# A change to a kernel

A Trainium2 kernel in raw Bass. Each change is traced through the code before it is run; then its result is given, and at the end why.

## The inputs

From the reference program:

~~~python
kernel_name = 'mk_gnn_resnorm_d1_gnn_r8_74b01e'
_drawn_inputs = setup_inputs
def setup_inputs(seed: int=0):
    np.random.seed(seed)
    _w = jnp.asarray
    def _rec_inputs():
        import jax
        import jax.numpy as jnp
        _gk = jax.random.key(seed)
        x = -8.776e-05 + 1 * jax.random.normal(jax.random.fold_in(_gk, 1), (6250, 256), jnp.float32)
        src = jax.random.randint(jax.random.fold_in(_gk, 2), (100000,), 0, 6250, jnp.int32)
        dst = jax.random.randint(jax.random.fold_in(_gk, 3), (100000,), 0, 6250, jnp.int32)
        _o = jnp.argsort(dst, stable=True)
        src = src[_o]
        dst = dst[_o]
        edge_type_16 = jax.random.randint(jax.random.fold_in(_gk, 12), (100000,), 0, 16, jnp.int32)
        edge_weight1 = jax.random.uniform(jax.random.fold_in(_gk, 13), (100000, 1), jnp.float32, 0.0, 0.999998)
        return (x, src, dst, edge_type_16, edge_weight1)
    x, src, dst, edge_type_16, edge_weight1 = _rec_inputs()
    def _L0_gnn_setup():
        import jax, jax.numpy as jnp
        import numpy as np
        N_NODES = 2500
        N_EDGES = 40000
        NUM_RELS = 16
        IN_FEAT = 256
        OUT_FEAT = 256
        key = jax.random.key(seed)
        k_h, k_w, k_n, k_s, k_d, k_r = jax.random.split(key, 6)
        h = jax.random.normal(k_h, (N_NODES, IN_FEAT), dtype=jnp.float32)
        weight = jax.random.normal(k_w, (NUM_RELS, IN_FEAT, OUT_FEAT), dtype=jnp.float32)
        norm = jax.random.uniform(k_n, (N_EDGES, 1), dtype=jnp.float32)
        src = jax.random.randint(k_s, (N_EDGES,), 0, N_NODES, dtype=jnp.int32)
        dst = jax.random.randint(k_d, (N_EDGES,), 0, N_NODES, dtype=jnp.int32)
        rel_type = jax.random.randint(k_r, (N_EDGES,), 0, NUM_RELS, dtype=jnp.int32)
        return {'h': h, 'weight': weight, 'norm': norm, 'src': src, 'dst': dst, 'rel_type': rel_type}
    _L0_gnn_all = _L0_gnn_setup()
    _L0_gnn_in = {k: v for k, v in _L0_gnn_all.items() if k in ('weight',)}
    del _L0_gnn_all
    return {'x': x, 'src': src, 'dst': dst, 'edge_type_16': edge_type_16, 'edge_weight1': edge_weight1, 'L0_gnn_weight': _L0_gnn_in['weight']}
def setup_inputs(seed=0):
    import zlib
    import numpy as np
    out = dict(_drawn_inputs(seed))
    spreads = {}
    factors = {}
    for name, (base, spread) in spreads.items():
        noise = np.random.default_rng([zlib.crc32(name.encode()), seed]).standard_normal(out[name].shape)
        drawn = base * np.exp(spread * noise) if base else spread * noise
        out[name] = jnp.asarray(drawn.astype(out[name].dtype))
    for name, factor in factors.items():
        out[name] = (out[name] * factor).astype(out[name].dtype)
    return out
~~~

## The kernel

This version passes the check below.

~~~python
import concourse.bass as bass
from concourse import mybir
from contextlib import ExitStack
P = 128
EPS = 1e-5
def resnorm_gnn(nc, x_rows, x_cols, weight, src_lanes, rel_lanes, dst_lanes, norm_lanes,
                dst_groups, out):
    f32, f32r, i32 = mybir.dt.float32, mybir.dt.float32r, mybir.dt.int32
    ALU, ACT, AX = mybir.AluOpType, mybir.ActivationFunctionType, mybir.AxisListType
    NODES, F = out.shape
    RELS = 2 * weight.shape[0]
    TILES = x_rows.shape[0] // P
    HALVES = F // P
    PAIRS = RELS // 2
    CHUNKS = src_lanes.shape[1]
    GROUP = 8
    HALF_GROUP = GROUP // 2
    GROUPS = CHUNKS // GROUP
    SLOTS = 2 * GROUP
    ROW = RELS * F
    LAST = NODES - (TILES - 1) * P
    assert TILES % 2 == 1 and GROUPS % 2 == 0
    table = nc.dram_tensor("table", [TILES * P * RELS, F], f32).ap()
    range_dram = nc.dram_tensor("range_dram", [GROUPS, 2], i32).ap()
    table_tiles = table.rearrange("(t p r) f -> t p (r f)", p=P, r=RELS)
    xc = x_cols.rearrange("(h p) n -> p h n", p=P)
    ctx = ExitStack()
    with ctx:
        def sb(name, shape, dt):
            return ctx.enter_context(nc.sbuf_tensor(name, shape, dt))
        def sem(name):
            return ctx.enter_context(nc.semaphore(name))
        stage = sb("stage", [P, 2, ROW], f32)
        w_raw = stage[:, :, :].rearrange("p a (k h n) -> p (a k) h n", h=HALVES, n=2 * F)
        rows = stage[:, :, :].rearrange("p a (s f) -> p (a s) f", f=F)
        w_split = sb("w_split", [P, 2, PAIRS, HALVES, 2 * F], f32r)
        msg = w_split[:, :, :, :, :].rearrange("p a k h (two f) -> p a (k h two) f", two=2)
        onehot = sb("onehot", [P, GROUP, P], f32r)
        x_raw = sb("x_raw", [P, 2, HALVES, P], f32)
        x_split = sb("x_split", [P, 2, 2, HALVES, P], f32r)
        acc = sb("acc", [P, TILES, F], f32)
        src_sb = sb("src_sb", [P, CHUNKS], i32)
        rel_sb = sb("rel_sb", [P, CHUNKS], i32)
        row_sb = sb("row_sb", [P, CHUNKS], i32)
        dst_sb = sb("dst_sb", [P, CHUNKS], i32)
        dst_f = sb("dst_f", [P, CHUNKS], f32)
        norm_sb = sb("norm_sb", [P, CHUNKS], f32)
        dst_rel = sb("dst_rel", [P, GROUP], f32)
        row_now = sb("row_now", [P, SLOTS], i32)
        lane = sb("lane", [P, P], f32)
        tile_base = sb("tile_base", [P, TILES], f32)
        dst_g = sb("dst_g", [GROUPS, GROUP * P], i32)
        span = sb("span", [GROUPS, 2], i32)
        span_tile = sb("span_tile", [GROUPS, 2], i32)
        ranges = sb("ranges", [1, 2 * GROUPS], i32)
        stats = sb("stats", [P, TILES, 6], f32)
        mean_var = sb("mean_var", [P, TILES, 2], f32)
        std = sb("std", [P, TILES], f32)
        rstd = sb("rstd", [P, TILES], f32)
        shift = sb("shift", [P, TILES], f32)
        eps = sb("eps", [P, 1], f32)
        bank = [ctx.enter_context(nc.psum_tensor(f"bank{k}", [P, 2 * F], f32)) for k in range(PAIRS)]
        w_in = [sem(f"w_in{k}") for k in range(PAIRS)]
        x_in = [sem("x_in0"), sem("x_in1")]
        w_hi_done, w_lo_done = sem("w_hi_done"), sem("w_lo_done")
        x_hi_done, x_lo_done = sem("x_hi_done"), sem("x_lo_done")
        bank_done = sem("bank_done")
        evac_act, evac_dve = sem("evac_act"), sem("evac_dve")
        stored = [sem("stored0"), sem("stored1")]
        edges_in, acc_in = sem("edges_in"), sem("acc_in")
        consts, span_done, span_out, ranges_in = sem("consts"), sem("span_done"), sem("span_out"), sem("ranges_in")
        rows_named, row_now_done = sem("rows_named"), sem("row_now_done")
        gathered = [sem(f"gathered{s}") for s in range(SLOTS)]
        pool_passed = sem("pool_passed")
        hi_done, lo_done = sem("hi_done"), sem("lo_done")
        dst_rel_done = sem("dst_rel_done")
        onehot_first, onehot_more = sem("onehot_first"), sem("onehot_more")
        sum_first, sum_more = sem("sum_first"), sem("sum_more")
        acc_done, stats_done, std_done, rstd_done = sem("acc_done"), sem("stats_done"), sem("std_done"), sem("rstd_done")
        norm_dve, norm_act = sem("norm_dve"), sem("norm_act")
        out_done = sem("out_done")
        block = ctx.enter_context(nc.Block())
        def col(t, i, n=1):
            return t[:, bass.ds(i, n)]
        @block.sync
        def _(sp):
            def load_x(n, b):
                sp.dma_start(x_raw[:, b], xc[:, :, bass.ds(n * P, P)]).then_inc(x_in[b], 16)
            def store(n, b):
                sp.wait_ge(evac_act, (PAIRS // 2) * (n + 1))
                sp.wait_ge(evac_dve, (PAIRS // 2) * (n + 1))
                sp.dma_start(table_tiles[bass.ds(n, 1)].rearrange("a p n -> (a p) n"),
                             stage[:, b]).then_inc(stored[b], 16)
            load_x(0, 0)
            for k in range(PAIRS):
                sp.dma_start(w_raw[:, k].rearrange("p h n -> p (h n)"), weight[k]).then_inc(w_in[k], 16)
                if k == 0:
                    load_x(1, 1)
            sp.dma_start(acc[:, :, :], x_rows.rearrange("(t p) f -> p t f", p=P)).then_inc(acc_in, 16)
            sp.wait_ge(x_lo_done, 1)
            load_x(2, 0)
            store(0, 0)
            with sp.Fori(0, TILES // 2 - 1) as i:
                for b in (1, 0):
                    n = 2 * i + 2 - b
                    sp.wait_ge(x_lo_done, n + 1)
                    load_x(n + 2, b)
                    store(n, b)
            for n, b in ((TILES - 2, 1), (TILES - 1, 0)):
                store(n, b)
            sp.wait_ge(span_done, 4)
            sp.dma_start(range_dram[:, :], span_tile[:, :]).then_inc(span_out, 16)
            sp.wait_ge(span_out, 16)
            sp.dma_start(ranges[:, :], range_dram.rearrange("g two -> (g two)").rearrange("(a n) -> a n", a=1)).then_inc(ranges_in, 16)
            BATCH = 8
            for t0 in range(0, TILES - 1, BATCH):
                t1 = t0 + BATCH
                sp.wait_ge(norm_dve, (t1 + 1) // 2)
                sp.wait_ge(norm_act, t1 // 2)
                sp.dma_start(out[t0 * P:t1 * P, :].rearrange("(t p) f -> p t f", p=P),
                             acc[:, t0:t1, :]).then_inc(out_done, 16)
            sp.wait_ge(norm_dve, TILES // 2 + 1)
            sp.dma_start(out[(TILES - 1) * P:NODES, :], acc[0:LAST, TILES - 1, :]).then_inc(out_done, 16)
            sp.wait_ge(out_done, 16 * ((TILES - 1) // BATCH + 1))
        @block.gpsimd
        def _(pool):
            pool.iota(lane[:, :], pattern=[[1, P]], base=0, channel_multiplier=0,
                      allow_small_or_imprecise_dtypes=True).then_inc(consts, 1)
            pool.iota(tile_base[:, :], pattern=[[P, TILES]], base=0, channel_multiplier=0,
                      allow_small_or_imprecise_dtypes=True).then_inc(consts, 1)
            pool.memset(eps[:, :], EPS).then_inc(consts, 1)
            def gather(g, b, first):
                pool.wait_ge(row_now_done, g + 1)
                pool.sem_inc(pool_passed, 1)
                for j in range(GROUP):
                    s = b * GROUP + j
                    if not first and j % HALF_GROUP == 0:
                        pool.wait_ge(lo_done, GROUP * (g - 2) + j + HALF_GROUP)
                        pool.sem_inc(pool_passed, 1)
                    pool.indirect_dma_start(
                        out=rows[:, s, :], out_offset=None, in_=table[:, :],
                        in_offset=bass.IndirectOffsetOnAxis(ap=row_now[:, s:s + 1], axis=0),
                    ).then_inc(gathered[s], 16)
            pool.wait_ge(stored[0], 16 * (TILES // 2 + 1))
            pool.wait_ge(stored[1], 16 * (TILES // 2))
            gather(0, 0, True)
            gather(1, 1, True)
            with pool.Fori(1, GROUPS // 2) as i:
                gather(2 * i, 0, False)
                gather(2 * i + 1, 1, False)
        @block.scalar
        def _(act):
            for dst_t, src_t in ((src_sb, src_lanes), (rel_sb, rel_lanes), (dst_sb, dst_lanes), (norm_sb, norm_lanes)):
                act.dma_start(dst_t[:, :], src_t[:, :]).then_inc(edges_in, 16)
            act.dma_start(dst_g[:, :], dst_groups[:, :]).then_inc(edges_in, 16)
            for k in range(PAIRS):
                act.wait_ge(w_in[k], 16)
                nc.scalar.activation(w_split[:, 0, k], w_raw[:, k], ACT.Copy).then_inc(w_hi_done, 1)
            def evacuate(n, b, uses):
                if uses is not None:
                    act.wait_ge(stored[b], 16 * uses)
                for k in range(0, PAIRS, 2):
                    act.wait_ge(bank_done, PAIRS * n + k + 1)
                    nc.scalar.activation(stage[:, b, k * 2 * F:(k + 1) * 2 * F], bank[k][:, :],
                                         ACT.Copy).then_inc(evac_act, 1)
            act.wait_ge(w_lo_done, PAIRS)
            evacuate(0, 0, None)
            evacuate(1, 1, None)
            evacuate(2, 0, 1)
            with act.Fori(1, TILES // 2) as i:
                evacuate(2 * i + 1, 1, i)
                evacuate(2 * i + 2, 0, i + 1)
            def name_rows(g, b):
                act.copy(row_now[:, b * GROUP:(b + 1) * GROUP], col(row_sb, g * GROUP, GROUP)).then_inc(row_now_done, 1)
            act.wait_ge(rows_named, 1)
            name_rows(0, 0)
            name_rows(1, 1)
            def scale(g, b, uses, more, first=False):
                if not first:
                    act.wait_ge(onehot_first, g)
                for j in range(GROUP):
                    s = b * GROUP + j
                    act.wait_ge(gathered[s], 16 * (uses + 1))
                    nc.scalar.activation(msg[:, 0, s, :], rows[:, s, :], ACT.Copy,
                                         scale=col(norm_sb, g * GROUP + j)).then_inc(hi_done, 1)
                if more:
                    name_rows(g + 2, b)
            scale(0, 0, 0, True, first=True)
            scale(1, 1, 0, True)
            with act.Fori(1, GROUPS // 2 - 1) as i:
                scale(2 * i, 0, i, True)
                scale(2 * i + 1, 1, i, True)
            scale(GROUPS - 2, 0, GROUPS // 2 - 1, False)
            scale(GROUPS - 1, 1, GROUPS // 2 - 1, False)
            act.wait_ge(stats_done, 2 * TILES)
            nc.scalar.activation(std[:, :], mean_var[:, :, 1], ACT.Sqrt, bias=eps[:, 0:1]).then_inc(std_done, 1)
            act.wait_ge(rstd_done, 2)
            for t in range(1, TILES, 2):
                nc.scalar.activation(acc[:, t, :], acc[:, t, :], ACT.Identity, bias=shift[:, t:t + 1],
                                     scale=rstd[:, t:t + 1]).then_inc(norm_act, 1)
        @block.vector
        def _(dve):
            def split_x(n, b, uses):
                dve.wait_ge(x_in[b], 16 * (uses + 1))
                nc.vector.tensor_copy(x_split[:, b, 0], x_raw[:, b]).then_inc(x_hi_done, 1)
                dve.wait_ge(x_hi_done, n + 1)
                nc.vector.tensor_tensor(x_split[:, b, 1], x_raw[:, b], x_split[:, b, 0].bitcast(f32),
                                        ALU.subtract).then_inc(x_lo_done, 1)
            def evacuate(n, b, uses):
                if uses is not None:
                    dve.wait_ge(stored[b], 16 * uses)
                for k in range(1, PAIRS, 2):
                    dve.wait_ge(bank_done, PAIRS * n + k + 1)
                    nc.vector.tensor_copy(stage[:, b, k * 2 * F:(k + 1) * 2 * F],
                                          bank[k][:, :]).then_inc(evac_dve, 1)
            split_x(0, 0, 0)
            for k in range(PAIRS):
                dve.wait_ge(w_hi_done, k + 1)
                nc.vector.tensor_tensor(w_split[:, 1, k], w_raw[:, k], w_split[:, 0, k].bitcast(f32),
                                        ALU.subtract).then_inc(w_lo_done, 1)
            split_x(1, 1, 0)
            dve.wait_ge(w_lo_done, PAIRS)
            evacuate(0, 0, None)
            dve.wait_ge(edges_in, 16 * 5)
            nc.vector.scalar_tensor_tensor(out=row_sb[:, :], in0=src_sb[:, :], scalar=float(RELS),
                                           in1=rel_sb[:, :], op0=ALU.mult, op1=ALU.add).then_inc(rows_named, 1)
            nc.vector.tensor_copy(dst_f[:, :], dst_sb[:, :]).then_inc(consts, 1)
            nc.vector.tensor_reduce(span[:, 0:1], dst_g[:, :], AX.X, ALU.min).then_inc(span_done, 1)
            nc.vector.tensor_reduce(span[:, 1:2], dst_g[:, :], AX.X, ALU.max).then_inc(span_done, 1)
            dve.wait_ge(span_done, 2)
            nc.vector.tensor_single_scalar(span_tile[:, :], span[:, :], P.bit_length() - 1,
                                           ALU.arith_shift_right).then_inc(span_done, 2)
            def tile_step(n, b, i, uses):
                dve.wait_ge(bank_done, PAIRS * n)
                split_x(n + 1, 1 - b, i + 1)
                evacuate(n, b, uses)
            tile_step(1, 1, 0, None)
            tile_step(2, 0, 0, 1)
            with dve.Fori(1, TILES // 2 - 1) as i:
                tile_step(2 * i + 1, 1, i, i)
                tile_step(2 * i + 2, 0, i, i + 1)
            n = TILES - 2
            dve.wait_ge(bank_done, PAIRS * n)
            split_x(n + 1, 0, TILES // 2)
            evacuate(n, 1, TILES // 2 - 1)
            evacuate(n + 1, 0, TILES // 2)
            more = dve.alloc_register("dve_more")
            dve.reg_mov(more, 0)
            rel_count = dve.alloc_register("dve_rel_count")
            dve.reg_mov(rel_count, 0)
            def open_tile(g, t, opened):
                nc.vector.tensor_scalar(dst_rel[:, :], col(dst_f, g * GROUP, GROUP), col(tile_base, t),
                                        None, ALU.subtract).then_inc(dst_rel_done, 1)
                dve.reg_add(rel_count, rel_count, 1)
                dve.wait_ge(dst_rel_done, dve.snap(rel_count))
                nc.vector.tensor_tensor(onehot[:, :, :],
                                        lane[:, :].rearrange("p (a n) -> p a n", a=1).to_broadcast([P, GROUP, P]),
                                        dst_rel[:, :].rearrange("p (g a) -> p g a", a=1).to_broadcast([P, GROUP, P]),
                                        ALU.is_equal).then_inc(opened, 1)
            def add_tile(g, b, t):
                nc.vector.tensor_tensor(acc[:, bass.ds(t, 1), :].rearrange("p a f -> p (a f)"),
                                        acc[:, bass.ds(t, 1), :].rearrange("p a f -> p (a f)"),
                                        bank[b][:, 0:F], ALU.add).then_inc(acc_done, 1)
            def group(g, b):
                lo = dve.value_load(ranges[0:1, bass.ds(2 * g, 1)], min_val=0, max_val=TILES - 1)
                hi = dve.value_load(ranges[0:1, bass.ds(2 * g + 1, 1)], min_val=0, max_val=TILES - 1)
                open_tile(g, lo, onehot_first)
                for j in range(GROUP):
                    s = b * GROUP + j
                    dve.wait_ge(hi_done, GROUP * g + j + 1)
                    nc.vector.scalar_tensor_tensor(out=msg[:, 1, s, :], in0=rows[:, s, :],
                                                   scalar=col(norm_sb, g * GROUP + j),
                                                   in1=msg[:, 0, s, :].bitcast(f32),
                                                   op0=ALU.mult, op1=ALU.subtract).then_inc(lo_done, 1)
                dve.wait_ge(sum_first, g + 1)
                add_tile(g, b, lo)
                with dve.If(lo < hi):
                    with dve.Fori(lo + 1, hi + 1) as t:
                        open_tile(g, t, onehot_more)
                        dve.reg_add(more, more, 1)
                        dve.wait_ge(sum_more, dve.snap(more))
                        add_tile(g, b, t)
            dve.wait_ge(consts, 4)
            dve.wait_ge(acc_in, 16)
            dve.wait_ge(ranges_in, 16)
            with dve.Fori(0, GROUPS // 2) as i:
                group(2 * i, 0)
                group(2 * i + 1, 1)
            dve.wait_ge(acc_done, dve.snap(more) + GROUPS)
            for t in range(TILES):
                nc.vector.bn_stats(stats[:, t, :], acc[:, t, :]).then_inc(stats_done, 1)
            dve.wait_ge(stats_done, TILES)
            for t in range(TILES):
                nc.vector.bn_aggr(mean_var[:, t, :], stats[:, t, :]).then_inc(stats_done, 1)
            dve.wait_ge(std_done, 1)
            nc.vector.reciprocal(rstd[:, :], std[:, :]).then_inc(rstd_done, 1)
            dve.wait_ge(rstd_done, 1)
            nc.vector.scalar_tensor_tensor(out=shift[:, :], in0=mean_var[:, :, 0], scalar=-1.0,
                                           in1=rstd[:, :], op0=ALU.mult, op1=ALU.mult).then_inc(rstd_done, 1)
            for t in range(0, TILES, 2):
                nc.vector.tensor_scalar(acc[:, t, :], acc[:, t, :], mean_var[:, t, 0:1], rstd[:, t:t + 1],
                                        ALU.subtract, ALU.mult).then_inc(norm_dve, 1)
        @block.tensor
        def _(pe):
            PARTS = ((0, 0), (0, 1), (1, 0))
            def transform(n, b, first):
                pe.wait_ge(x_lo_done, n + 1)
                for k in range(PAIRS):
                    if first:
                        pe.wait_ge(w_lo_done, k + 1)
                    else:
                        evac = evac_dve if k % 2 else evac_act
                        pe.wait_ge(evac, (PAIRS // 2) * (n - 1) + k // 2 + 1)
                    steps = [(a, c, h) for a, c in PARTS for h in range(HALVES)]
                    for m, (a, c, h) in enumerate(steps):
                        last = nc.tensor.matmul(bank[k][:, :], x_split[:, b, a, h], w_split[:, c, k, h],
                                                start=m == 0, stop=m == len(steps) - 1)
                    last.then_inc(bank_done, 1)
            transform(0, 0, True)
            with pe.Fori(0, TILES // 2) as i:
                transform(2 * i + 1, 1, False)
                transform(2 * i + 2, 0, False)
            more = pe.alloc_register("pe_more")
            pe.reg_mov(more, 0)
            def sum_chunk(b, j, last_inc):
                s = b * GROUP + j
                for a in range(2):
                    last = nc.tensor.matmul(bank[b][:, 0:F], onehot[:, j, :], msg[:, a, s, :],
                                            start=j == 0 and a == 0, stop=j == GROUP - 1 and a == 1)
                if j == GROUP - 1:
                    last.then_inc(last_inc, 1)
            def group(g, b):
                lo = pe.value_load(ranges[0:1, bass.ds(2 * g, 1)], min_val=0, max_val=TILES - 1)
                hi = pe.value_load(ranges[0:1, bass.ds(2 * g + 1, 1)], min_val=0, max_val=TILES - 1)
                pe.wait_ge(onehot_first, g + 1)
                for j in range(GROUP):
                    pe.wait_ge(lo_done, GROUP * g + j + 1)
                    sum_chunk(b, j, sum_first)
                with pe.If(lo < hi):
                    with pe.Fori(lo + 1, hi + 1):
                        pe.reg_add(more, more, 1)
                        pe.wait_ge(onehot_more, pe.snap(more))
                        for j in range(GROUP):
                            sum_chunk(b, j, sum_more)
            pe.wait_ge(evac_act, (PAIRS // 2) * TILES)
            pe.wait_ge(evac_dve, (PAIRS // 2) * TILES)
            pe.wait_ge(ranges_in, 16)
            with pe.Fori(0, GROUPS // 2) as i:
                group(2 * i, 0)
                group(2 * i + 1, 1)
def kernel(x, src, dst, edge_type_16, edge_weight1, L0_gnn_weight):
    import numpy as np
    import concourse.bacc as bacc
    from concourse.bass_utils import run_bass_kernel_spmd
    x, w = np.asarray(x), np.asarray(L0_gnn_weight)
    nodes, feats = x.shape
    rels = w.shape[0]
    edges = np.asarray(src).shape[0]
    tiles = -(-nodes // P)
    group = 8
    chunks = -(-edges // (P * 2 * group)) * 2 * group
    x_rows = np.concatenate([x, np.zeros((tiles * P - nodes, feats), x.dtype)])
    def padded(a, fill):
        a = np.asarray(a).reshape(-1)
        return np.concatenate([a, np.full(chunks * P - edges, fill, a.dtype)])
    def lanes(a):
        return np.ascontiguousarray(a.reshape(chunks, P).T)
    dst_flat = padded(dst, nodes - 1)
    arrays = {
        "x_rows": x_rows,
        "x_cols": np.ascontiguousarray(x_rows.T),
        "weight": np.ascontiguousarray(w.reshape(rels // 2, 2, feats // P, P, feats).transpose(0, 3, 2, 1, 4))
                    .reshape(rels // 2, P, -1),
        "src_lanes": lanes(padded(src, 0)),
        "rel_lanes": lanes(padded(edge_type_16, 0)),
        "dst_lanes": lanes(dst_flat),
        "norm_lanes": lanes(padded(edge_weight1, 0)),
        "dst_groups": dst_flat.reshape(chunks // group, group * P),
    }
    nc = bacc.Bacc("TRN2", target_bir_lowering=False, num_devices=1)
    args = [nc.dram_tensor(n, a.shape, mybir.dt.from_np(a.dtype), kind="ExternalInput").ap()
            for n, a in arrays.items()]
    out = nc.dram_tensor("out", (nodes, feats), mybir.dt.float32, kind="ExternalOutput").ap()
    resnorm_gnn(nc, *args, out)
    result = run_bass_kernel_spmd(nc, [arrays], core_ids=[0])
    return result.results[0]["out"]
~~~

## The check

Each version is built for the chip and then run in the instruction-level simulator with its race detector on. The run must end, and the outputs must be finite and agree with the reference within bounds. A version can fail by a data race, a semaphore race, a deadlock, NaN or inf, wrong values, a read of memory that it has not written, or a refusal by the build. The simulator fills memory that was never written with NaN and refuses most reads of bytes that still belong to an earlier tile.

## Change 1, to the kernel above

~~~diff
--- before.py
+++ after.py
@@ -3,13 +3,13 @@
 from contextlib import ExitStack
 P = 128
 EPS = 1e-5
-def resnorm_gnn(nc, x_rows, x_cols, weight, src_lanes, rel_lanes, dst_lanes, norm_lanes,
+def resnorm_gnn(nc, x_cols, weight, src_lanes, rel_lanes, dst_lanes, norm_lanes,
                 dst_groups, out):
     f32, f32r, i32 = mybir.dt.float32, mybir.dt.float32r, mybir.dt.int32
     ALU, ACT, AX = mybir.AluOpType, mybir.ActivationFunctionType, mybir.AxisListType
     NODES, F = out.shape
     RELS = 2 * weight.shape[0]
-    TILES = x_rows.shape[0] // P
+    TILES = x_cols.shape[1] // P
     HALVES = F // P
     PAIRS = RELS // 2
     CHUNKS = src_lanes.shape[1]
@@ -17,11 +17,14 @@
     HALF_GROUP = GROUP // 2
     GROUPS = CHUNKS // GROUP
     SLOTS = 2 * GROUP
+    BATCH = 4
+    BATCHES = TILES // BATCH
     ROW = RELS * F
     LAST = NODES - (TILES - 1) * P
-    assert TILES % 2 == 1 and GROUPS % 2 == 0
+    assert TILES % (2 * BATCH) == 1 and GROUPS % 2 == 0
     table = nc.dram_tensor("table", [TILES * P * RELS, F], f32).ap()
-    range_dram = nc.dram_tensor("range_dram", [GROUPS, 2], i32).ap()
+    first_dram = nc.dram_tensor("first_dram", [GROUPS, 1], i32).ap()
+    further_dram = nc.dram_tensor("further_dram", [GROUPS, 1], i32).ap()
     table_tiles = table.rearrange("(t p r) f -> t p (r f)", p=P, r=RELS)
     xc = x_cols.rearrange("(h p) n -> p h n", p=P)
     ctx = ExitStack()
@@ -38,28 +41,32 @@
         onehot = sb("onehot", [P, GROUP, P], f32r)
         x_raw = sb("x_raw", [P, 2, HALVES, P], f32)
         x_split = sb("x_split", [P, 2, 2, HALVES, P], f32r)
-        acc = sb("acc", [P, TILES, F], f32)
+        acc = sb("acc", [P, HALVES, (TILES + 1) * P], f32)
         src_sb = sb("src_sb", [P, CHUNKS], i32)
         rel_sb = sb("rel_sb", [P, CHUNKS], i32)
         row_sb = sb("row_sb", [P, CHUNKS], i32)
         dst_sb = sb("dst_sb", [P, CHUNKS], i32)
-        dst_f = sb("dst_f", [P, CHUNKS], f32)
+        dst_off = sb("dst_off", [P, CHUNKS], f32)
         norm_sb = sb("norm_sb", [P, CHUNKS], f32)
         dst_rel = sb("dst_rel", [P, GROUP], f32)
         row_now = sb("row_now", [P, SLOTS], i32)
         lane = sb("lane", [P, P], f32)
-        tile_base = sb("tile_base", [P, TILES], f32)
+        window_base = sb("window_base", [P, TILES], f32)
+        ident = sb("ident", [P, P], f32)
+        first_all = sb("first_all", [P, GROUPS], i32)
         dst_g = sb("dst_g", [GROUPS, GROUP * P], i32)
-        span = sb("span", [GROUPS, 2], i32)
-        span_tile = sb("span_tile", [GROUPS, 2], i32)
-        ranges = sb("ranges", [1, 2 * GROUPS], i32)
-        stats = sb("stats", [P, TILES, 6], f32)
-        mean_var = sb("mean_var", [P, TILES, 2], f32)
-        std = sb("std", [P, TILES], f32)
-        rstd = sb("rstd", [P, TILES], f32)
-        shift = sb("shift", [P, TILES], f32)
+        span = sb("span", [GROUPS, 3], i32)
+        further_col = sb("further_col", [GROUPS, 1], i32)
+        further = sb("further", [1, GROUPS], i32)
+        stats = sb("stats", [P, 2, BATCH, 6], f32)
+        mean_var = sb("mean_var", [P, 2, BATCH, 2], f32)
+        std = sb("std", [P, 2, BATCH], f32)
+        rstd = sb("rstd", [P, 2, BATCH], f32)
+        shift = sb("shift", [P, 2, BATCH], f32)
+        out_sb = rows[:, 0:2 * BATCH, :]
         eps = sb("eps", [P, 1], f32)
-        bank = [ctx.enter_context(nc.psum_tensor(f"bank{k}", [P, 2 * F], f32)) for k in range(PAIRS)]
+        psum = ctx.enter_context(nc.psum_tensor("psum", [P, PAIRS, 2 * F], f32))
+        bank = [psum[:, k, :] for k in range(PAIRS)]
         w_in = [sem(f"w_in{k}") for k in range(PAIRS)]
         x_in = [sem("x_in0"), sem("x_in1")]
         w_hi_done, w_lo_done = sem("w_hi_done"), sem("w_lo_done")
@@ -69,6 +76,7 @@
         stored = [sem("stored0"), sem("stored1")]
         edges_in, acc_in = sem("edges_in"), sem("acc_in")
         consts, span_done, span_out, ranges_in = sem("consts"), sem("span_done"), sem("span_out"), sem("ranges_in")
+        ident_zero, acc_tail, dst_off_done = sem("ident_zero"), sem("acc_tail"), sem("dst_off_done")
         rows_named, row_now_done = sem("rows_named"), sem("row_now_done")
         gathered = [sem(f"gathered{s}") for s in range(SLOTS)]
         pool_passed = sem("pool_passed")
@@ -76,9 +84,12 @@
         dst_rel_done = sem("dst_rel_done")
         onehot_first, onehot_more = sem("onehot_first"), sem("onehot_more")
         sum_first, sum_more = sem("sum_first"), sem("sum_more")
-        acc_done, stats_done, std_done, rstd_done = sem("acc_done"), sem("stats_done"), sem("std_done"), sem("rstd_done")
+        all_added = sem("all_added")
+        acc_done, turned = sem("acc_done"), sem("turned")
+        stats_done, aggr_done, std_done, rstd_done = sem("stats_done"), sem("aggr_done"), sem("std_done"), sem("rstd_done")
+        shift_done, stats_seen = sem("shift_done"), sem("stats_seen")
         norm_dve, norm_act = sem("norm_dve"), sem("norm_act")
-        out_done = sem("out_done")
+        out_done = [sem("out_done0"), sem("out_done1")]
         block = ctx.enter_context(nc.Block())
         def col(t, i, n=1):
             return t[:, bass.ds(i, n)]
@@ -96,7 +107,7 @@
                 sp.dma_start(w_raw[:, k].rearrange("p h n -> p (h n)"), weight[k]).then_inc(w_in[k], 16)
                 if k == 0:
                     load_x(1, 1)
-            sp.dma_start(acc[:, :, :], x_rows.rearrange("(t p) f -> p t f", p=P)).then_inc(acc_in, 16)
+            sp.dma_start(acc[:, :, 0:TILES * P], xc).then_inc(acc_in, 16)
             sp.wait_ge(x_lo_done, 1)
             load_x(2, 0)
             store(0, 0)
@@ -109,26 +120,35 @@
             for n, b in ((TILES - 2, 1), (TILES - 1, 0)):
                 store(n, b)
             sp.wait_ge(span_done, 4)
-            sp.dma_start(range_dram[:, :], span_tile[:, :]).then_inc(span_out, 16)
-            sp.wait_ge(span_out, 16)
-            sp.dma_start(ranges[:, :], range_dram.rearrange("g two -> (g two)").rearrange("(a n) -> a n", a=1)).then_inc(ranges_in, 16)
-            BATCH = 8
-            for t0 in range(0, TILES - 1, BATCH):
-                t1 = t0 + BATCH
-                sp.wait_ge(norm_dve, (t1 + 1) // 2)
-                sp.wait_ge(norm_act, t1 // 2)
-                sp.dma_start(out[t0 * P:t1 * P, :].rearrange("(t p) f -> p t f", p=P),
-                             acc[:, t0:t1, :]).then_inc(out_done, 16)
-            sp.wait_ge(norm_dve, TILES // 2 + 1)
-            sp.dma_start(out[(TILES - 1) * P:NODES, :], acc[0:LAST, TILES - 1, :]).then_inc(out_done, 16)
-            sp.wait_ge(out_done, 16 * ((TILES - 1) // BATCH + 1))
+            sp.dma_start(first_dram[:, :], span[:, 0:1]).then_inc(span_out, 16)
+            sp.dma_start(further_dram[:, :], further_col[:, :]).then_inc(span_out, 16)
+            sp.wait_ge(span_out, 32)
+            sp.dma_start(first_all[:, :], first_dram.rearrange("g a -> a g").to_broadcast([P, GROUPS])).then_inc(ranges_in, 16)
+            sp.dma_start(further[:, :], further_dram.rearrange("g a -> a g")).then_inc(ranges_in, 16)
+            def store_out(q, b):
+                sp.wait_ge(norm_dve, (BATCH // 2) * (q + 1))
+                sp.wait_ge(norm_act, (BATCH // 2) * (q + 1))
+                sp.dma_start(out[bass.ds(q * BATCH * P, BATCH * P), :].rearrange("(t p) f -> p t f", p=P),
+                             out_sb[:, b * BATCH:(b + 1) * BATCH, :]).then_inc(out_done[b], 16)
+            with sp.Fori(0, BATCHES // 2) as i:
+                store_out(2 * i, 0)
+                store_out(2 * i + 1, 1)
+            sp.wait_ge(norm_dve, (BATCH // 2) * BATCHES + 1)
+            sp.dma_start(out[(TILES - 1) * P:NODES, :], out_sb[0:LAST, 0, :]).then_inc(out_done[0], 16)
+            sp.wait_ge(out_done[0], 16 * (BATCHES // 2 + 1))
+            sp.wait_ge(out_done[1], 16 * (BATCHES // 2))
         @block.gpsimd
         def _(pool):
             pool.iota(lane[:, :], pattern=[[1, P]], base=0, channel_multiplier=0,
                       allow_small_or_imprecise_dtypes=True).then_inc(consts, 1)
-            pool.iota(tile_base[:, :], pattern=[[P, TILES]], base=0, channel_multiplier=0,
+            pool.iota(window_base[:, :], pattern=[[P, TILES]], base=0, channel_multiplier=0,
                       allow_small_or_imprecise_dtypes=True).then_inc(consts, 1)
             pool.memset(eps[:, :], EPS).then_inc(consts, 1)
+            pool.memset(acc[:, :, TILES * P:], 0.0).then_inc(acc_tail, 1)
+            pool.memset(ident[:, :], 0.0).then_inc(ident_zero, 1)
+            pool.wait_ge(ident_zero, 1)
+            pool.affine_select(out=ident[:, :], in_=ident[:, :], compare_op=ALU.not_equal, fill=1.0, base=0,
+                               pattern=[[-1, P]], channel_multiplier=1).then_inc(consts, 1)
             def gather(g, b, first):
                 pool.wait_ge(row_now_done, g + 1)
                 pool.sem_inc(pool_passed, 1)
@@ -161,7 +181,7 @@
                     act.wait_ge(stored[b], 16 * uses)
                 for k in range(0, PAIRS, 2):
                     act.wait_ge(bank_done, PAIRS * n + k + 1)
-                    nc.scalar.activation(stage[:, b, k * 2 * F:(k + 1) * 2 * F], bank[k][:, :],
+                    nc.scalar.activation(stage[:, b, k * 2 * F:(k + 1) * 2 * F], bank[k],
                                          ACT.Copy).then_inc(evac_act, 1)
             act.wait_ge(w_lo_done, PAIRS)
             evacuate(0, 0, None)
@@ -192,12 +212,24 @@
                 scale(2 * i + 1, 1, i, True)
             scale(GROUPS - 2, 0, GROUPS // 2 - 1, False)
             scale(GROUPS - 1, 1, GROUPS // 2 - 1, False)
-            act.wait_ge(stats_done, 2 * TILES)
-            nc.scalar.activation(std[:, :], mean_var[:, :, 1], ACT.Sqrt, bias=eps[:, 0:1]).then_inc(std_done, 1)
-            act.wait_ge(rstd_done, 2)
-            for t in range(1, TILES, 2):
-                nc.scalar.activation(acc[:, t, :], acc[:, t, :], ACT.Identity, bias=shift[:, t:t + 1],
-                                     scale=rstd[:, t:t + 1]).then_inc(norm_act, 1)
+            def normalise(q, b, uses, tiles):
+                act.wait_ge(aggr_done, q * BATCH + tiles)
+                nc.scalar.activation(std[:, b, 0:tiles], mean_var[:, b, 0:tiles, 1], ACT.Sqrt,
+                                     bias=eps[:, 0:1]).then_inc(std_done, 1)
+                if tiles == 1:
+                    return
+                if uses is not None:
+                    act.wait_ge(out_done[b], 16 * uses)
+                act.wait_ge(shift_done, q + 1)
+                for t in range(1, BATCH, 2):
+                    nc.scalar.activation(out_sb[:, b * BATCH + t, :], bank[b * BATCH + t][:, 0:F], ACT.Identity,
+                                         bias=shift[:, b, t:t + 1], scale=rstd[:, b, t:t + 1]).then_inc(norm_act, 1)
+            normalise(0, 0, None, BATCH)
+            normalise(1, 1, None, BATCH)
+            with act.Fori(1, BATCHES // 2) as i:
+                normalise(2 * i, 0, i, BATCH)
+                normalise(2 * i + 1, 1, i, BATCH)
+            normalise(BATCHES, 0, BATCHES // 2, 1)
         @block.vector
         def _(dve):
             def split_x(n, b, uses):
@@ -212,7 +244,7 @@
                 for k in range(1, PAIRS, 2):
                     dve.wait_ge(bank_done, PAIRS * n + k + 1)
                     nc.vector.tensor_copy(stage[:, b, k * 2 * F:(k + 1) * 2 * F],
-                                          bank[k][:, :]).then_inc(evac_dve, 1)
+                                          bank[k]).then_inc(evac_dve, 1)
             split_x(0, 0, 0)
             for k in range(PAIRS):
                 dve.wait_ge(w_hi_done, k + 1)
@@ -224,12 +256,13 @@
             dve.wait_ge(edges_in, 16 * 5)
             nc.vector.scalar_tensor_tensor(out=row_sb[:, :], in0=src_sb[:, :], scalar=float(RELS),
                                            in1=rel_sb[:, :], op0=ALU.mult, op1=ALU.add).then_inc(rows_named, 1)
-            nc.vector.tensor_copy(dst_f[:, :], dst_sb[:, :]).then_inc(consts, 1)
             nc.vector.tensor_reduce(span[:, 0:1], dst_g[:, :], AX.X, ALU.min).then_inc(span_done, 1)
             nc.vector.tensor_reduce(span[:, 1:2], dst_g[:, :], AX.X, ALU.max).then_inc(span_done, 1)
             dve.wait_ge(span_done, 2)
-            nc.vector.tensor_single_scalar(span_tile[:, :], span[:, :], P.bit_length() - 1,
-                                           ALU.arith_shift_right).then_inc(span_done, 2)
+            nc.vector.tensor_tensor(span[:, 2:3], span[:, 1:2], span[:, 0:1], ALU.subtract).then_inc(span_done, 1)
+            dve.wait_ge(span_done, 3)
+            nc.vector.tensor_single_scalar(further_col[:, :], span[:, 2:3], P.bit_length() - 1,
+                                           ALU.arith_shift_right).then_inc(span_done, 1)
             def tile_step(n, b, i, uses):
                 dve.wait_ge(bank_done, PAIRS * n)
                 split_x(n + 1, 1 - b, i + 1)
@@ -246,25 +279,17 @@
             evacuate(n + 1, 0, TILES // 2)
             more = dve.alloc_register("dve_more")
             dve.reg_mov(more, 0)
-            rel_count = dve.alloc_register("dve_rel_count")
-            dve.reg_mov(rel_count, 0)
-            def open_tile(g, t, opened):
-                nc.vector.tensor_scalar(dst_rel[:, :], col(dst_f, g * GROUP, GROUP), col(tile_base, t),
-                                        None, ALU.subtract).then_inc(dst_rel_done, 1)
-                dve.reg_add(rel_count, rel_count, 1)
-                dve.wait_ge(dst_rel_done, dve.snap(rel_count))
+            def lane_is(offsets, opened):
                 nc.vector.tensor_tensor(onehot[:, :, :],
                                         lane[:, :].rearrange("p (a n) -> p a n", a=1).to_broadcast([P, GROUP, P]),
-                                        dst_rel[:, :].rearrange("p (g a) -> p g a", a=1).to_broadcast([P, GROUP, P]),
+                                        offsets.rearrange("p (g a) -> p g a", a=1).to_broadcast([P, GROUP, P]),
                                         ALU.is_equal).then_inc(opened, 1)
-            def add_tile(g, b, t):
-                nc.vector.tensor_tensor(acc[:, bass.ds(t, 1), :].rearrange("p a f -> p (a f)"),
-                                        acc[:, bass.ds(t, 1), :].rearrange("p a f -> p (a f)"),
-                                        bank[b][:, 0:F], ALU.add).then_inc(acc_done, 1)
+            def add_window(node, b):
+                place = acc[:, :, bass.ds(node, P)]
+                nc.vector.tensor_tensor(place, place, psum[:, HALVES * b:HALVES * (b + 1), 0:P],
+                                        ALU.add).then_inc(acc_done, 1)
             def group(g, b):
-                lo = dve.value_load(ranges[0:1, bass.ds(2 * g, 1)], min_val=0, max_val=TILES - 1)
-                hi = dve.value_load(ranges[0:1, bass.ds(2 * g + 1, 1)], min_val=0, max_val=TILES - 1)
-                open_tile(g, lo, onehot_first)
+                lane_is(col(dst_off, g * GROUP, GROUP), onehot_first)
                 for j in range(GROUP):
                     s = b * GROUP + j
                     dve.wait_ge(hi_done, GROUP * g + j + 1)
@@ -272,34 +297,58 @@
                                                    scalar=col(norm_sb, g * GROUP + j),
                                                    in1=msg[:, 0, s, :].bitcast(f32),
                                                    op0=ALU.mult, op1=ALU.subtract).then_inc(lo_done, 1)
+                node = dve.value_load(first_all[0:1, bass.ds(g, 1)], min_val=0, max_val=NODES - 1)
+                windows = dve.value_load(further[0:1, bass.ds(g, 1)], min_val=0, max_val=TILES - 1)
                 dve.wait_ge(sum_first, g + 1)
-                add_tile(g, b, lo)
-                with dve.If(lo < hi):
-                    with dve.Fori(lo + 1, hi + 1) as t:
-                        open_tile(g, t, onehot_more)
+                add_window(node, b)
+                with dve.If(windows > 0):
+                    with dve.Fori(1, windows + 1) as w:
+                        nc.vector.tensor_scalar(dst_rel[:, :], col(dst_off, g * GROUP, GROUP), col(window_base, w),
+                                                None, ALU.subtract).then_inc(dst_rel_done, 1)
                         dve.reg_add(more, more, 1)
+                        dve.wait_ge(dst_rel_done, dve.snap(more))
+                        lane_is(dst_rel[:, :], onehot_more)
                         dve.wait_ge(sum_more, dve.snap(more))
-                        add_tile(g, b, t)
+                        add_window(nc.s_assert_within(node + w * P, 0, NODES - 1), b)
             dve.wait_ge(consts, 4)
             dve.wait_ge(acc_in, 16)
-            dve.wait_ge(ranges_in, 16)
+            dve.wait_ge(acc_tail, 1)
+            dve.wait_ge(ranges_in, 32)
+            nc.vector.tensor_tensor(dst_off[:, :].rearrange("p (g c) -> p g c", c=GROUP),
+                                    dst_sb[:, :].rearrange("p (g c) -> p g c", c=GROUP),
+                                    first_all[:, :].rearrange("p (g a) -> p g a", a=1).to_broadcast([P, GROUPS, GROUP]),
+                                    ALU.subtract).then_inc(dst_off_done, 1)
+            dve.wait_ge(dst_off_done, 1)
             with dve.Fori(0, GROUPS // 2) as i:
                 group(2 * i, 0)
                 group(2 * i + 1, 1)
             dve.wait_ge(acc_done, dve.snap(more) + GROUPS)
-            for t in range(TILES):
-                nc.vector.bn_stats(stats[:, t, :], acc[:, t, :]).then_inc(stats_done, 1)
-            dve.wait_ge(stats_done, TILES)
-            for t in range(TILES):
-                nc.vector.bn_aggr(mean_var[:, t, :], stats[:, t, :]).then_inc(stats_done, 1)
-            dve.wait_ge(std_done, 1)
-            nc.vector.reciprocal(rstd[:, :], std[:, :]).then_inc(rstd_done, 1)
-            dve.wait_ge(rstd_done, 1)
-            nc.vector.scalar_tensor_tensor(out=shift[:, :], in0=mean_var[:, :, 0], scalar=-1.0,
-                                           in1=rstd[:, :], op0=ALU.mult, op1=ALU.mult).then_inc(rstd_done, 1)
-            for t in range(0, TILES, 2):
-                nc.vector.tensor_scalar(acc[:, t, :], acc[:, t, :], mean_var[:, t, 0:1], rstd[:, t:t + 1],
-                                        ALU.subtract, ALU.mult).then_inc(norm_dve, 1)
+            dve.sem_inc(all_added, 1)
+            def normalise(q, b, uses, tiles):
+                for t in range(tiles):
+                    dve.wait_ge(turned, q * BATCH + t + 1)
+                    nc.vector.bn_stats(stats[:, b, t, :], bank[b * BATCH + t][:, 0:F]).then_inc(stats_done, 1)
+                dve.wait_ge(stats_done, q * BATCH + tiles)
+                dve.sem_inc(stats_seen, 1)
+                for t in range(tiles):
+                    nc.vector.bn_aggr(mean_var[:, b, t, :], stats[:, b, t, :]).then_inc(aggr_done, 1)
+                dve.wait_ge(std_done, q + 1)
+                nc.vector.reciprocal(rstd[:, b, 0:tiles], std[:, b, 0:tiles]).then_inc(rstd_done, 1)
+                dve.wait_ge(rstd_done, q + 1)
+                nc.vector.scalar_tensor_tensor(out=shift[:, b, 0:tiles], in0=mean_var[:, b, 0:tiles, 0], scalar=-1.0,
+                                               in1=rstd[:, b, 0:tiles], op0=ALU.mult, op1=ALU.mult).then_inc(shift_done, 1)
+                if uses is not None:
+                    dve.wait_ge(out_done[b], 16 * uses)
+                for t in range(0, tiles, 2):
+                    nc.vector.tensor_scalar(out_sb[:, b * BATCH + t, :], bank[b * BATCH + t][:, 0:F],
+                                            mean_var[:, b, t, 0:1], rstd[:, b, t:t + 1],
+                                            ALU.subtract, ALU.mult).then_inc(norm_dve, 1)
+            normalise(0, 0, None, BATCH)
+            normalise(1, 1, None, BATCH)
+            with dve.Fori(1, BATCHES // 2) as i:
+                normalise(2 * i, 0, i, BATCH)
+                normalise(2 * i + 1, 1, i, BATCH)
+            normalise(BATCHES, 0, BATCHES // 2, 1)
         @block.tensor
         def _(pe):
             PARTS = ((0, 0), (0, 1), (1, 0))
@@ -313,7 +362,7 @@
                         pe.wait_ge(evac, (PAIRS // 2) * (n - 1) + k // 2 + 1)
                     steps = [(a, c, h) for a, c in PARTS for h in range(HALVES)]
                     for m, (a, c, h) in enumerate(steps):
-                        last = nc.tensor.matmul(bank[k][:, :], x_split[:, b, a, h], w_split[:, c, k, h],
+                        last = nc.tensor.matmul(bank[k], x_split[:, b, a, h], w_split[:, c, k, h],
                                                 start=m == 0, stop=m == len(steps) - 1)
                     last.then_inc(bank_done, 1)
             transform(0, 0, True)
@@ -322,32 +371,46 @@
                 transform(2 * i + 2, 0, False)
             more = pe.alloc_register("pe_more")
             pe.reg_mov(more, 0)
-            def sum_chunk(b, j, last_inc):
+            def sum_chunk(b, j, done):
                 s = b * GROUP + j
-                for a in range(2):
-                    last = nc.tensor.matmul(bank[b][:, 0:F], onehot[:, j, :], msg[:, a, s, :],
-                                            start=j == 0 and a == 0, stop=j == GROUP - 1 and a == 1)
+                for h in range(HALVES):
+                    for a in range(2):
+                        last = nc.tensor.matmul(psum[:, HALVES * b + h, 0:P], msg[:, a, s, h * P:(h + 1) * P],
+                                                onehot[:, j, :], start=j == 0 and a == 0,
+                                                stop=j == GROUP - 1 and a == 1)
                 if j == GROUP - 1:
-                    last.then_inc(last_inc, 1)
+                    last.then_inc(done, 1)
             def group(g, b):
-                lo = pe.value_load(ranges[0:1, bass.ds(2 * g, 1)], min_val=0, max_val=TILES - 1)
-                hi = pe.value_load(ranges[0:1, bass.ds(2 * g + 1, 1)], min_val=0, max_val=TILES - 1)
+                windows = pe.value_load(further[0:1, bass.ds(g, 1)], min_val=0, max_val=TILES - 1)
                 pe.wait_ge(onehot_first, g + 1)
                 for j in range(GROUP):
                     pe.wait_ge(lo_done, GROUP * g + j + 1)
                     sum_chunk(b, j, sum_first)
-                with pe.If(lo < hi):
-                    with pe.Fori(lo + 1, hi + 1):
+                with pe.If(windows > 0):
+                    with pe.Fori(1, windows + 1):
                         pe.reg_add(more, more, 1)
                         pe.wait_ge(onehot_more, pe.snap(more))
                         for j in range(GROUP):
                             sum_chunk(b, j, sum_more)
             pe.wait_ge(evac_act, (PAIRS // 2) * TILES)
             pe.wait_ge(evac_dve, (PAIRS // 2) * TILES)
-            pe.wait_ge(ranges_in, 16)
+            pe.wait_ge(ranges_in, 32)
             with pe.Fori(0, GROUPS // 2) as i:
                 group(2 * i, 0)
                 group(2 * i + 1, 1)
+            def turn(q, b, tiles, first):
+                for t in range(tiles):
+                    if not first:
+                        pe.wait_ge(norm_act if t % 2 else norm_dve, (BATCH // 2) * (q - 2) + t // 2 + 1)
+                    for h in range(HALVES):
+                        last = nc.tensor.transpose(bank[b * BATCH + t][:, h * P:(h + 1) * P],
+                                                   acc[:, h, bass.ds((q * BATCH + t) * P, P)], ident[:, :])
+                    last.then_inc(turned, 1)
+            pe.wait_ge(consts, 4)
+            pe.wait_ge(all_added, 1)
+            for q in range(BATCHES):
+                turn(q, q % 2, BATCH, q < 2)
+            turn(BATCHES, 0, 1, False)
 def kernel(x, src, dst, edge_type_16, edge_weight1, L0_gnn_weight):
     import numpy as np
     import concourse.bacc as bacc
@@ -367,7 +430,6 @@
         return np.ascontiguousarray(a.reshape(chunks, P).T)
     dst_flat = padded(dst, nodes - 1)
     arrays = {
-        "x_rows": x_rows,
         "x_cols": np.ascontiguousarray(x_rows.T),
         "weight": np.ascontiguousarray(w.reshape(rels // 2, 2, feats // P, P, feats).transpose(0, 3, 2, 1, 4))
                     .reshape(rels // 2, P, -1),
~~~

### Trace

1. Hunks in order.
 - Signature and constants: `x_rows` is dropped, TILES comes from `x_cols.shape[1] // P`, and BATCH=4 and BATCHES are new. `range_dram` becomes `first_dram` and `further_dram`.
 - SBUF and PSUM: `acc` turns feature-major as [P,2,(TILES+1)*P]. `dst_off`, `window_base`, `ident`, `first_all`, `further_col` and `further` are new. The statistics buffers get two halves, `out_sb` aliases `rows` 0..7, and one `psum` tensor holds eight banks.
 - Semaphores: `ident_zero`, `acc_tail`, `dst_off_done`, `all_added`, `turned`, `aggr_done`, `shift_done`, `stats_seen` and a paired `out_done` are new.
 - sync: the acc load comes from `xc`, and the range round trip and the output stores change.
 - gpsimd: a tail memset and the identity are added.
 - scalar: normalisation runs per batch of four tiles.
 - vector: span arithmetic, windows, `add_window` and batched statistics.
 - tensor: the summing matmul swaps its operands, and `turn` transposes.
 - Host: `x_rows` leaves `arrays`.

2. Numbers. 6250 nodes give TILES=49, `49 % 8 == 1`, BATCHES=12 and LAST=106. Chunks are 784 and GROUPS is 98. The host dict order x_cols, weight, src, rel, dst, norm, dst_groups matches the signature. SBUF growth is about 1 KiB in `acc` plus under 1 KiB elsewhere. The total is near 185,100 bytes against about 208 KiB. PSUM is 8 × 2 KiB = 16 KiB, exactly the partition.

3. Span arithmetic. Two reduces bring `span_done` to 2. The subtract after `wait_ge(span_done, 2)` gives 3, and the shift after the wait for 3 gives 4. SP waits for 4. Both stores share `span_out`, but the wait is for the full 32, so no partial count can satisfy it. Both reloads share `ranges_in`, and DVE and PE wait for 32. `first_dram.rearrange("g a -> a g")` is a contiguous run of 98 words, broadcast over 128 partitions as a source, which the Trainium skill allows.

4. Constants. `consts` gets lane, window_base, eps and affine_select, which is 4. The removed `dst_f` copy took its increment with it, so `wait_ge(consts, 4)` still balances. The identity memset is followed by `pool.wait_ge(ident_zero, 1)` before the in-place select. With p-j != 0 the zero stays; otherwise 1.0 is filled. That is an identity.

5. Is all of `acc` written before use? The DMA writes columns 0:6272 of each half and the memset 6272:6400. They are disjoint in bytes although interleaved by half. DVE waits `acc_in` and `acc_tail`. A window starts at most at node 6249 and ends at 6376, below 6400. For w ≥ 1, node + 128w ≤ max dst ≤ 6249, because windows = (max-min) >> 7, so the asserted range holds. `window_base` column w ≤ 48 exists.

6. Values. `dst_off` is dst minus the group's minimum, and `dst_g` row g holds the same 1024 edges as columns 8g..8g+7 of the lanes. Window w matches offsets 128w..128w+127. The sum is msg.T @ onehot: K = edges, M = 128 features, N = 128 nodes, into `psum[:, 2b+h, 0:P]`. Each h has its own bank, so do the interleaved groups clear each other's bits? Start is at j=0, a=0 of each h, in different banks, so they do not. `add_window` reads [P,2,128] from PSUM and adds to acc[:, h, node..], one PSUM input only.

7. Successive windows now overlap in `acc`, and the old `dst_rel_done` wait before each first one-hot is gone. Can add(g) read stale add(g-1)? Between them DVE issues eight `lo_done` operations of group g. PE waits `lo_done` ≥ 8g+8 for the last matmul and only then raises `sum_first` to g+1, for which DVE waits. VectorE is a strict FIFO, so those `lo_done` counts lie after add(g-1). This is a real semaphore round trip. Inside the further-window loop, the wait on `dst_rel_done` follows the previous add, and `more` rises once per `dst_rel_done` increment.

8. Reuse of onehot and banks. `lane_is(g)` follows `sum_first` ≥ g and any `sum_more`, so PE has finished reading. PE refills bank pair b after `onehot_first` ≥ g+1, behind add(g-1) and add(g-2) on DVE. PE fills pair 0,1 while DVE is concerned with 2,3 or nothing. ACT overwrites `msg` slots of g-2 after `onehot_first` ≥ g, which follows the sums of g-2.

9. Transposes. DVE waits `acc_done` ≥ more+98, then increments `all_added`, and PE waits for it and for `consts`. fp32 in, fp32 out, two transposes at columns 0 and 128 of one bank. The second clears bits, not data, and the Trainium skill's PSUM page states that packed transposes with first_mm are fine. Banks 4-7 were released by the evac waits, 0-3 by `all_added`.

10. Bank reuse in `turn`. q=2, t=0 waits `norm_dve` ≥ 1; t=3 waits `norm_act` ≥ 2; q=11, t=3 waits `norm_act` ≥ 20; q=12, t=0 waits `norm_dve` ≥ 21. Each tile q-2 gives two increments per engine, so the counts match. On odd banks DVE's `bn_stats` also read. ACT's normalisation waited `shift_done`, which is later on DVE, so `norm_act` covers it. DVE's even banks and ACT's odd banks never coincide.

11. Small buffers. `bn_aggr` follows `stats_done` ≥ 4q+tiles. ACT waits `aggr_done`, DVE waits `std_done` ≥ q+1, then `rstd_done` ≥ q+1. Could DVE overwrite rstd or shift of half b while ACT still reads them? For q ≤ 11, `turned` for t=3 of q+2 lies behind `norm_act` of q. At q=12 PE waits only for `norm_dve`, which would leave ACT's q=10 reads unguarded. However, `std_done` ≥ 13 is raised by ACT after those activations in its FIFO, and only column 0 is written while ACT reads 1 and 3. Closed twice.

12. `out_sb` over gathered rows: DVE's writes follow every `hi_done` wait, so ACT's reads and the gathers are finished. ACT's writes follow `aggr_done`, behind DVE's reads. Batch q=2i waits `out_done[0]` ≥ 16i. The next store on that semaphore needs both `norm_dve` and `norm_act`, so it cannot mix in. The final wait is 16*7 and 16*6, and the stores number 7 and 6. `norm_dve` ends at 24+1=25, as waited. The last dynamic output slice is 5632..6143, inside 6250.

13. Deadlock: PE q=2 needs norms of q=0, which need only `turned` of q=0. ACT's Sqrt for q+1 follows its norms of q, which need `shift_done` q+1, issued by DVE before it turns to q+1. SP's stores need norms only. No cycle. Padding nodes have zero x and finite `rstd` through eps, and rows past 106 are not stored.

14. Weighing. No fault was found. The riskiest new access is the overlapping read-modify-write of `acc` by `add_window`, closed by `dve.wait_ge(sum_first, g + 1)` through `lo_done`. The remaining doubt is how the builder takes `nc.s_assert_within` on an engine value and the dynamic 3-D slices; the printed lines show no violation. The forecast is a pass.

Verdict before the run: it passes the check (chance of passing: 82 in 100).

### Result

The version passed the check.

## Why change 1 passed

A near version was refused by the build:

~~~text
AssertionError: a register-held lhsT / LDWEIGHTS address is not supported with float32 operands
  line 448, in kernel: resnorm_gnn(nc, *args, out)
  line 351, in resnorm_gnn: @block.tensor
  line 413, in _: turn(2 * i, 0, BATCH, False)
  line 405, in turn: last = nc.tensor.transpose(bank[b * BATCH + t][:, h * P:(h + 1) * P],
~~~

From that version to this one:

~~~diff
--- before.py
+++ after.py
@@ -88,5 +88,5 @@
         acc_done, turned = sem("acc_done"), sem("turned")
         stats_done, aggr_done, std_done, rstd_done = sem("stats_done"), sem("aggr_done"), sem("std_done"), sem("rstd_done")
-        shift_done = sem("shift_done")
+        shift_done, stats_seen = sem("shift_done"), sem("stats_seen")
         norm_dve, norm_act = sem("norm_dve"), sem("norm_act")
         out_done = [sem("out_done0"), sem("out_done1")]
@@ -329,6 +329,7 @@
                     dve.wait_ge(turned, q * BATCH + t + 1)
                     nc.vector.bn_stats(stats[:, b, t, :], bank[b * BATCH + t][:, 0:F]).then_inc(stats_done, 1)
+                dve.wait_ge(stats_done, q * BATCH + tiles)
+                dve.sem_inc(stats_seen, 1)
                 for t in range(tiles):
-                    dve.wait_ge(stats_done, q * BATCH + t + 1)
                     nc.vector.bn_aggr(mean_var[:, b, t, :], stats[:, b, t, :]).then_inc(aggr_done, 1)
                 dve.wait_ge(std_done, q + 1)
@@ -408,9 +409,6 @@
             pe.wait_ge(consts, 4)
             pe.wait_ge(all_added, 1)
-            turn(0, 0, BATCH, True)
-            turn(1, 1, BATCH, True)
-            with pe.Fori(1, BATCHES // 2) as i:
-                turn(2 * i, 0, BATCH, False)
-                turn(2 * i + 1, 1, BATCH, False)
+            for q in range(BATCHES):
+                turn(q, q % 2, BATCH, q < 2)
             turn(BATCHES, 0, 1, False)
 def kernel(x, src, dst, edge_type_16, edge_weight1, L0_gnn_weight):
~~~

The easiest place to break is `turn`. It gives `acc[:, h, bass.ds((q * BATCH + t) * P, P)]` to `nc.tensor.transpose` as the data, with `ident` as the other operand. That data takes the weight-side (lhsT) place, and both `acc` and `ident` are `f32`.

The rule comes from the message: "a register-held lhsT / LDWEIGHTS address is not supported with float32 operands".

The near version called `turn(2 * i, 0, BATCH, False)` inside `pe.Fori(1, BATCHES // 2)`. There `q` was a register value, so the column start of `acc` was register-held, and the build stopped at that transpose.

This version has `for q in range(BATCHES):`, a Python loop, so every start is a build-time constant. The last is `turn(BATCHES, 0, 1, False)`, also constant. `bass.ds` alone does not make the address dynamic.

The group loop stays a `pe.Fori`, but its matmuls index `msg`, `onehot` and `psum` only with the Python values `b`, `j`, `a` and `h`, so their addresses are constant too. DVE does use register-held starts, as in `add_window`, but those are not weight loads. The ordering in the sums and the batches is closed by the waits, as traced.

On a chip. No chip run of this version is shown, and a pass in the simulator leaves that open.

The trace in hindsight. The forecast was right. No step decided the builder's risk: step 9 checked the transposes' dtypes and banks, but never whether the `acc` start was constant. Step 14 left "dynamic 3-D slices" and `nc.s_assert_within` as a doubt resting on the unseen builder; the pass settles both for the build.

Step 2 is false in "under 1 KiB elsewhere": outside `acc` the buffers shrink, with 1,656 bytes new against 2,948 removed, a fall of 1,292. With the 1,024 bytes added to `acc`, the total falls by 268. Its total near 185,100 holds (185,128).

Steps 7, 8, 10, 11 and 12 close the real ordering risks, with two slips of wording. In step 10, two increments per engine come from each batch of four tiles, not from each tile. In step 11, "For q ≤ 11" is true of the batch that overwrites; batch 12 has no t=3, so the `turned` argument covers the reads of q ≤ 9, and the `std_done` argument covers q=10.

To carry over. When a change adds fp32 transposes or matmuls on TensorE, check whether the weight-side operand's start comes from a Python value or from a `Fori` index, since the build refuses a register-held one.
